# A change to a kernel

A Trainium2 kernel in Tile for eight cores. Each change is traced through the code before it is run; then its result is given, and at the end why.

## The inputs

From the reference program:

~~~python
kernel_name = 'mk_flamingo_gated_d1_seqx_r4_f548e4'
~~~

The reference program's inputs, by name, type and shape, before any split over the cores:

~~~text
x: bfloat16 [8, 256, 1024]
ctx_4096: bfloat16 [8, 256, 1024]
g_xattn: bfloat16 [1]
g_ffn: bfloat16 [1]
L0_xattn_Wt: bfloat16 [256, 256]
L0_xattn_Wp: bfloat16 [256, 256]
L0_xattn_Wg: bfloat16 [256, 256]
L0_xattn_Wz: bfloat16 [256, 32]
L0_xattn_gn_w: bfloat16 [256]
L0_xattn_gn_b: bfloat16 [256]
L0_ffn_W_base: bfloat16 [1024, 1024]
L0_ffn_b_base: bfloat16 [1024]
L0_ffn_W_router: bfloat16 [8, 1024]
L0_ffn_A_stack: bfloat16 [8, 16, 1024]
L0_ffn_B_stack: bfloat16 [8, 1024, 16]
~~~

## The kernel

This version passes the check below.

~~~python
import concourse.bass as bass
from concourse import mybir
from concourse.masks import make_identity
from concourse.libnrt import PhysicalAddress, logical_to_physical_core_id, get_dma_mask_from_physical
F32 = mybir.dt.float32
BF = mybir.dt.bfloat16
ALU = mybir.AluOpType
ACT = mybir.ActivationFunctionType
EPS = 1e-5
AXES = ("core_a", "core_b", "hbm")
def input_shard_spec():
    return {
        "x": (AXES, None, None),
        "ctx_4096": (AXES, None, None),
        "L0_ffn_W_base": (None, AXES),
        "L0_ffn_W_router": (None, AXES),
        "L0_ffn_A_stack": (None, None, AXES),
        "L0_ffn_B_stack": (None, AXES, None),
    }
def _route(arm):
    rank = arm.logical % 8
    base = arm.logical - rank
    tgt = logical_to_physical_core_id(base, 0, trn_type="TRN2")
    pa = PhysicalAddress.from_phys(tgt, node_id=0)
    masks = {
        r: get_dma_mask_from_physical(logical_to_physical_core_id(base + r, 0, trn_type="TRN2"), tgt)
        for r in range(1, 8)
    }
    return rank, pa, masks, sum(bin(m).count("1") for m in masks.values())
def kernel(tc, ins, outs):
    nc = tc.nc
    out = outs[0]
    V, S, G, T = nc.vector, nc.scalar, nc.gpsimd, nc.tensor
    E = mybir.EngineType
    with (
        tc.sbuf_pool(name="sb", bufs=1) as sb,
        tc.sbuf_pool(name="junk", bufs=2) as jk,
        tc.psum_pool(name="pZ", bufs=1) as ps_z,
        tc.psum_pool(name="pG", bufs=2) as ps_g,
        tc.psum_pool(name="pP", bufs=2) as ps_p,
        tc.psum_pool(name="pC", bufs=2) as ps_c,
        tc.manual_schedule(engines={E.PE, E.DVE, E.Activation, E.Pool, E.SP}),
    ):
        def tile(shape, dt, name):
            return sb.tile(shape, dt, name=name)
        x = [tile([128, 1024], BF, f"x{h}") for h in range(2)]
        c = [tile([128, 1024], BF, f"c{h}") for h in range(2)]
        wp = tile([128, 2, 256], BF, "wp")
        wg = tile([128, 2, 256], BF, "wg")
        wt = tile([128, 2, 256], BF, "wt")
        wz = tile([128, 2, 32], BF, "wz")
        wn = [tile([128, 4, 128], BF, f"wn{n}") for n in range(2)]
        an = tile([128, 128], BF, "an")
        rn = tile([8, 128], BF, "rn")
        bn = tile([128, 8, 16], BF, "bn")
        gg = tile([128, 2], BF, "gg")
        gnw = tile([128, 2], BF, "gnw")
        gnb = tile([128, 2], BF, "gnb")
        bbr = tile([1, 1024], BF, "bbr")
        wnv = ins["L0_ffn_W_base"].rearrange("(n b p) d -> n p b d", n=2, p=128)
        nc.sync.dma_start(out=x[0][:], in_=ins["x"][0, 0:128, :])
        nc.scalar.dma_start(out=gg[:, 0:1], in_=ins["g_xattn"][None, :].to_broadcast([128, 1]))
        nc.scalar.dma_start(out=gg[:, 1:2], in_=ins["g_ffn"][None, :].to_broadcast([128, 1]))
        nc.sync.dma_start(out=x[1][:], in_=ins["x"][0, 128:256, :])
        nc.scalar.dma_start(out=wz[:], in_=ins["L0_xattn_Wz"].rearrange("(h p) c -> p h c", p=128))
        nc.scalar.dma_start(out=bbr[:], in_=ins["L0_ffn_b_base"][None, :])
        nc.sync.dma_start(out=wp[:], in_=ins["L0_xattn_Wp"].rearrange("(h p) c -> p h c", p=128))
        nc.sync.dma_start(out=wg[:], in_=ins["L0_xattn_Wg"].rearrange("(h p) c -> p h c", p=128))
        nc.sync.dma_start(out=c[0][:], in_=ins["ctx_4096"][0, 0:128, :])
        nc.sync.dma_start(out=wt[:], in_=ins["L0_xattn_Wt"].rearrange("(h p) c -> p h c", p=128))
        nc.sync.dma_start(out=c[1][:], in_=ins["ctx_4096"][0, 128:256, :])
        nc.sync.dma_start(out=wn[0][:], in_=wnv[0])
        nc.sync.dma_start(out=an[:], in_=ins["L0_ffn_A_stack"].rearrange("e r d -> (e r) d"))
        nc.sync.dma_start(out=rn[:], in_=ins["L0_ffn_W_router"][:, :])
        nc.sync.dma_start(out=wn[1][:], in_=wnv[1])
        nc.sync.dma_start(out=bn[:], in_=ins["L0_ffn_B_stack"].rearrange("e p r -> p e r"))
        da = tile([128, 1], F32, "da")
        V.memset(da[:], 0.0)
        dz = tile([128, 512], BF, "dz")
        V.memset(dz[:], 0.0)
        S.activation(da[:], da[:], ACT.Exp)
        ident = tile([128, 128], BF, "ident")
        make_identity(nc, ident[:])
        G.dma_start(out=gnw[:], in_=ins["L0_xattn_gn_w"].rearrange("(h p) -> p h", p=128), allow_slow_non_contiguous=True)
        G.dma_start(out=gnb[:], in_=ins["L0_xattn_gn_b"].rearrange("(h p) -> p h", p=128), allow_slow_non_contiguous=True)
        ones = tile([128, 128], F32, "ones")
        onesn = tile([128, 128], F32, "onesn")
        V.memset(ones[:], 0.0)
        for g in range(4):
            V.memset(ones[32 * g:32 * g + 32, 32 * g:32 * g + 32], 1.0)
        V.tensor_scalar(onesn[:], ones[:], 1.0 / 32768, None, op0=ALU.mult)
        m8 = [tile([128, 8], F32, f"m8_{h}") for h in range(2)]
        for h in range(2):
            V.memset(m8[h][:], 3.0e38)
        mhalf = tile([128, 1], F32, "mhalf")
        V.memset(mhalf[:], -0.5)
        epsc = tile([128, 1], F32, "epsc")
        V.memset(epsc[:], EPS)
        onesr = tile([1, 128], BF, "onesr")
        V.memset(onesr[:], 1.0)
        zp, gp, pp, po, ph = {}, {}, {}, {}, {}
        def hsl(h):
            return slice(h * 128, (h + 1) * 128)
        def nsl(n):
            return slice(n * 512, (n + 1) * 512)
        def warm(dst, n):
            for _ in range(n):
                T.matmul(dst, lhsT=dz[:, 0:128], rhs=dz[:], start=True, stop=True)
        gp[0, 0] = ps_g.tile([128, 512], F32, name="pg")
        gp[0, 1] = ps_g.tile([128, 512], F32, name="pg")
        warm(gp[0, 0][:], 5)
        thb = tile([128, 1024], BF, "thb")
        th = tile([128, 2], F32, "th")
        th32 = tile([128, 1], F32, "th32")
        S.activation(th[:], gg[:], ACT.Tanh)
        for n in range(2):
            pbb = ps_c.tile([128, 512], F32, name="pt")
            T.matmul(pbb[:], lhsT=onesr[:], rhs=bbr[:, nsl(n)], start=True, stop=True)
            S.activation(thb[:, nsl(n)], pbb[:], ACT.Copy, scale=th[:, 1:2])
        warm(gp[0, 0][:], 2)
        stx = [tile([128, 2, 6], F32, f"stx{h}") for h in range(2)]
        mv = [tile([128, 2], F32, f"mv{h}") for h in range(2)]
        rs = [tile([128, 1], F32, f"rs{h}") for h in range(2)]
        mhl = [tile([128, 2], BF, f"mhl{h}") for h in range(2)]
        wpT = [tile([128, 256], BF, f"wpT{h}") for h in range(2)]
        wgT = tile([128, 2, 256], BF, "wgT")
        wph = [tile([128, 256], BF, f"wph{j}") for j in range(2)]
        wpl = [tile([128, 256], BF, f"wpl{j}") for j in range(2)]
        wzT = tile([128, 2, 32], BF, "wzT")
        bd = tile([128, 2, 128], BF, "bd")
        wztT = tile([128, 2, 256], BF, "wztT")
        gw = tile([128, 2], F32, "gw")
        gb = tile([128, 2], F32, "gb")
        def rsqrt_x(h):
            G.tensor_tensor(rs[h][:], rs[h][:], mhalf[:], op=ALU.pow)
        def transpose_w(w, pt):
            for j in range(2):
                for h in range(2):
                    T.transpose(pt[:, j, h * 128:(h + 1) * 128], w[:, h, j * 128:(j + 1) * 128], ident[:])
        V.transpose(wzT[:], wz[:])
        for h in range(2):
            V.tensor_tensor(
                bd[:, h, :].rearrange("p (g o) -> p g o", g=4),
                wzT[:, h:h + 1, :].to_broadcast([128, 4, 32]),
                ones[:].rearrange("p (g o) -> p g o", g=4), op=ALU.mult)
        V.tensor_scalar(th32[:], th[:, 1:2], 32.0, None, op0=ALU.mult)
        V.bn_stats(stx[0][:, 0, :], x[0][:, nsl(0)])
        V.bn_stats(stx[0][:, 1, :], x[0][:, nsl(1)])
        V.bn_stats(stx[1][:, 0, :], x[1][:, nsl(0)])
        V.bn_aggr(mv[0][:], stx[0][:])
        V.bn_stats(stx[1][:, 1, :], x[1][:, nsl(1)])
        V.tensor_scalar(rs[0][:], mv[0][:, 1:2], EPS, None, op0=ALU.add)
        rsqrt_x(0)
        V.bn_aggr(mv[1][:], stx[1][:])
        V.tensor_copy(mhl[0][:, 0:1], mv[0][:, 0:1])
        V.tensor_scalar(rs[1][:], mv[1][:, 1:2], EPS, None, op0=ALU.add)
        rsqrt_x(1)
        G.tensor_scalar(gw[:], gnw[:], th[:, 0:1], None, op0=ALU.mult)
        G.tensor_scalar(gb[:], gnb[:], th[:, 0:1], None, op0=ALU.mult)
        pt = ps_c.tile([128, 2, 256], BF, name="pt")
        transpose_w(wp, pt)
        for j in range(2):
            S.copy(wpT[j][:], pt[:, j, :])
        pt = ps_c.tile([128, 2, 256], BF, name="pt")
        transpose_w(wg, pt)
        S.activation(wph[0][:], wpT[0][:], ACT.Copy, scale=rs[0][:])
        S.copy(wgT[:], pt[:])
        V.tensor_copy(mhl[1][:, 0:1], mv[1][:, 0:1])
        V.scalar_tensor_tensor(wpl[0][:], wpT[0][:], rs[0][:], wph[0][:], op0=ALU.mult, op1=ALU.subtract)
        for h in range(2):
            V.tensor_tensor(mhl[h][:, 1:2], mv[h][:, 0:1], mhl[h][:, 0:1], op=ALU.subtract)
        V.tensor_scalar(wph[1][:], wpT[1][:], rs[1][:], None, op0=ALU.mult)
        V.scalar_tensor_tensor(wpl[1][:], wpT[1][:], rs[1][:], wph[1][:], op0=ALU.mult, op1=ALU.subtract)
        warm(gp[0, 0][:], 4)
        pt = ps_c.tile([128, 2, 256], F32, name="pt")
        for j in range(2):
            for h in range(2):
                T.matmul(pt[:, j, h * 128:(h + 1) * 128], lhsT=wt[:, h, j * 128:(j + 1) * 128], rhs=bd[:, h, :], start=True, stop=True)
        rec = [[tile([128, 8, 512], BF, f"rec{h}{n}") for n in range(2)] for h in range(2)]
        payA = tile([128, 648], BF, "payA")
        payB = tile([128, 640], BF, "payB")
        RA = tile([128, 8, 648], BF, "RA")
        RB = tile([128, 8, 640], BF, "RB")
        xr = [tile([128, 1024], BF, f"xr{h}") for h in range(2)]
        z = [tile([128, 1024], BF, f"z{h}") for h in range(2)]
        xrs = [tile([128, 1], F32, f"xrs{h}") for h in range(2)]
        sta = [[tile([128, 1], F32, f"sta{h}{n}") for n in range(2)] for h in range(2)]
        stz = [tile([128, 2], F32, f"stz{h}") for h in range(2)]
        gs = [[tile([128, 512], F32, f"gs{h}{n}") for n in range(2)] for h in range(2)]
        u = [[tile([128, 512], BF, f"u{h}{n}") for n in range(2)] for h in range(2)]
        x2c = [[tile([128, 512], BF, f"x2c{h}{n}") for n in range(2)] for h in range(2)]
        x2f = [[tile([128, 512], BF, f"x2f{h}{n}") for n in range(2)] for h in range(2)]
        x2T = [[tile([128, 4, 128], BF, f"x2T{h}{n}") for n in range(2)] for h in range(2)]
        r2 = [tile([128, 1], F32, f"r2_{h}") for h in range(2)]
        r2t = [tile([128, 1], F32, f"r2t_{h}") for h in range(2)]
        hT = [tile([128, 128], BF, f"hT{h}") for h in range(2)]
        pm = tile([128, 2], F32, "pm")
        names = "muez nvar nmzr nmxr k1 k2 t e rg agw s bias mean2".split()
        sm = [{k: tile([128, 2 if k == "muez" else 1], F32, f"{k}{h}") for k in names} for h in range(2)]
        def mm_g(h, n):
            if (h, n) not in gp:
                gp[h, n] = ps_g.tile([128, 512], F32, name="pg")
            for j in range(2):
                T.matmul(gp[h, n][:], lhsT=wgT[:, j, hsl(h)], rhs=c[j][:, nsl(n)], start=j == 0, stop=j == 1)
            S.copy(gs[h][n][:], gp[h, n][:])
        def mm_z(h):
            zp[h] = ps_z.tile([128, 1024], F32, name="pz")
            for n in range(2):
                for j in range(2):
                    T.matmul(zp[h][:, nsl(n)], lhsT=wztT[:, j, hsl(h)], rhs=c[j][:, nsl(n)], start=j == 0, stop=j == 1)
        def z_copy(h):
            S.activation(z[h][:], zp[h][:], ACT.Identity, accum_out=stz[h][:, 0:1])
        def z_square(h):
            jz = jk.tile([128, 1024], BF, name="jz")
            S.activation(jz[:], zp[h][:], ACT.Square, accum_out=stz[h][:, 1:2])
        def mm_pm():
            pmp = ps_c.tile([128, 2], F32, name="pt")
            for h in range(2):
                seq = [(w, j, i) for j in range(2) for w in (wph, wpl) for i in range(2)]
                for k, (w, j, i) in enumerate(seq):
                    T.matmul(pmp[:, h:h + 1], lhsT=w[j][:, hsl(h)], rhs=mhl[j][:, i:i + 1], start=k == 0, stop=k == 7)
            V.tensor_copy(pm[:], pmp[:])
        def mm_p(h, n, part=range(4)):
            if 0 in part:
                pp[h, n] = ps_p.tile([128, 512], F32, name="pp")
            for i, (w, j) in enumerate((w, j) for j in range(2) for w in (wph, wpl)):
                if i in part:
                    T.matmul(pp[h, n][:], lhsT=w[j][:, hsl(h)], rhs=x[j][:, nsl(n)], start=i == 0, stop=i == 3)
        def att_row(h, n):
            jp = jk.tile([128, 512], BF, name="jp")
            V.scalar_tensor_tensor(jp[:], pp[h, n][:], pm[:, h:h + 1], gs[h][n][:], op0=ALU.subtract, op1=ALU.mult, accum_out=sta[h][n][:])
        def residual(h):
            V.scalar_tensor_tensor(xr[h][:], c[h][:], th[:, 0:1], x[h][:], op0=ALU.mult, op1=ALU.add, accum_out=xrs[h][:])
        def z_group(h):
            m = sm[h]
            gz = ps_c.tile([128, 2], F32, name="pt")
            T.matmul(gz[:], lhsT=onesn[:], rhs=stz[h][:], start=True, stop=True)
            V.tensor_copy(m["muez"][:], gz[:])
            V.tensor_scalar(m["nmzr"][:], stz[h][:, 0:1], -1.0 / 1024, None, op0=ALU.mult)
            V.scalar_tensor_tensor(m["nvar"][:], m["muez"][:, 0:1], m["muez"][:, 0:1], m["muez"][:, 1:2], op0=ALU.mult, op1=ALU.subtract)
        def center(h):
            V.tensor_scalar(sm[h]["nmxr"][:], xrs[h][:], -1.0 / 1024, None, op0=ALU.mult)
        ga = {}
        def att_sum(h):
            ga[h] = ps_p.tile([128, 1], F32, name="pp")
            for n in range(2):
                T.matmul(ga[h][:], lhsT=ones[:], rhs=sta[h][n][:], start=n == 0, stop=n == 1)
        def att_group(h):
            m = sm[h]
            V.tensor_scalar(m["t"][:], ga[h][:], m["nvar"][:], -1.0, op0=ALU.mult, op1=ALU.mult)
            V.scalar_tensor_tensor(m["e"][:], ga[h][:], m["t"][:], epsc[:], op0=ALU.mult, op1=ALU.add)
            G.tensor_tensor(m["rg"][:], m["e"][:], mhalf[:], op=ALU.pow)
            V.tensor_tensor(m["agw"][:], ga[h][:], gw[:, h:h + 1], op=ALU.mult)
            V.scalar_tensor_tensor(m["k1"][:], m["nmzr"][:], -1.0, m["muez"][:, 0:1], op0=ALU.mult, op1=ALU.subtract)
            V.tensor_tensor(m["k2"][:], gb[:, h:h + 1], m["nmxr"][:], op=ALU.subtract)
        ss = [[tile([128, 1], F32, f"ss{h}{n}") for n in range(2)] for h in range(2)]
        def scale_shift(h):
            m = sm[h]
            V.tensor_tensor(m["s"][:], m["agw"][:], m["rg"][:], op=ALU.mult)
            V.scalar_tensor_tensor(m["bias"][:], m["s"][:], m["nmzr"][:], m["nmxr"][:], op0=ALU.mult, op1=ALU.add)
            for n in range(2):
                V.tensor_scalar(u[h][n][:], z[h][:, nsl(n)], m["s"][:], m["bias"][:], op0=ALU.mult, op1=ALU.add)
            for n in range(2):
                V.tensor_tensor(x2c[h][n][:], u[h][n][:], xr[h][:, nsl(n)], op=ALU.add)
            V.scalar_tensor_tensor(m["mean2"][:], m["s"][:], m["k1"][:], m["k2"][:], op0=ALU.mult, op1=ALU.add)
        def x2_transpose(h, n):
            px = ps_c.tile([128, 512], BF, name="pt")
            for k in range(4):
                T.transpose(px[:, k * 128:(k + 1) * 128], x2c[h][n][:, k * 128:(k + 1) * 128], ident[:])
            V.tensor_copy(x2T[h][n][:].rearrange("p k t -> p (k t)"), px[:])
        def norm2_sum(h):
            for n in range(2):
                jq = jk.tile([128, 512], BF, name="jq")
                S.activation(jq[:], x2c[h][n][:], ACT.Square, accum_out=ss[h][n][:])
        def norm2(h):
            G.tensor_scalar(ss[h][0][:], ss[h][0][:], ss[h][1][:], 1024 * EPS, op0=ALU.add, op1=ALU.add)
            G.tensor_tensor(r2[h][:], ss[h][0][:], mhalf[:], op=ALU.pow)
            G.tensor_tensor(r2t[h][:], r2[h][:], th32[:], op=ALU.mult)
        def add_back(h, n):
            V.scalar_tensor_tensor(x2f[h][n][:], x2c[h][n][:], sm[h]["mean2"][:], thb[:, nsl(n)], op0=ALU.add, op1=ALU.add)
        def mm_router(h):
            ph[h] = ps_c.tile([128, 136], F32, name="pt")
            for k in range(8):
                T.matmul(ph[h][:], lhsT=x2T[h][k // 4][:, k % 4, :], rhs=RA[:, k, 512:648], start=k == 0, stop=k == 7)
        def mm_base(h, n):
            po[h, n] = ps_g.tile([128, 512], F32, name="pg")
            for k in range(8):
                T.matmul(po[h, n][:], lhsT=x2T[h][k // 4][:, k % 4, :], rhs=(RA, RB)[n][:, k, 0:512], start=k == 0, stop=False)
        hw = [tile([128, 128], BF, f"hw{h}") for h in range(2)]
        mx = [tile([128, 8], F32, f"mx{h}") for h in range(2)]
        mr = [tile([128, 8], F32, f"mr{h}") for h in range(2)]
        dl = [tile([128, 8], F32, f"dl{h}") for h in range(2)]
        ex = [tile([128, 8], F32, f"ex{h}") for h in range(2)]
        cmb = [tile([128, 8], F32, f"cmb{h}") for h in range(2)]
        den = [tile([128, 1], F32, f"den{h}") for h in range(2)]
        def top2(h):
            lg = ph[h][:, 128:136]
            V.max(mx[h][:], lg)
            V.tensor_copy(m8[h][:, 0:2], mx[h][:, 0:2])
            V.tensor_scalar(dl[h][:], lg, mx[h][:, 0:1], 32.0, op0=ALU.subtract, op1=ALU.mult)
            V.match_replace(mr[h][:], in_to_replace=m8[h][:], in_values=lg, imm_value=-3.0e38)
            S.activation(ex[h][:], dl[h][:], ACT.Exp, scale=r2[h][:])
        def combine(h):
            V.scalar_tensor_tensor(cmb[h][:], mr[h][:], -2.9e38, ex[h][:], op0=ALU.is_le, op1=ALU.mult, accum_out=den[h][:])
            V.reciprocal(den[h][:], den[h][:])
            V.scalar_tensor_tensor(hw[h][:].rearrange("p (e r) -> p e r", e=8), ph[h][:, 0:128].rearrange("p (e r) -> p e r", e=8),
                                   den[h][:], cmb[h][:].unsqueeze(2).to_broadcast([128, 8, 16]), op0=ALU.mult, op1=ALU.mult)
        def hw_transpose(h):
            pl = ps_c.tile([128, 128], BF, name="pt")
            T.transpose(pl[:], hw[h][:], ident[:])
            V.tensor_copy(hT[h][:], pl[:])
        def mm_lora(h, n):
            T.matmul(po[h, n][:], lhsT=hT[h][:], rhs=RB[:, 4 * n:4 * n + 4, 512:640], start=False, stop=True)
        def output(cc, h, n):
            ot = tile([128, 512], BF, f"ot{h}{n}")
            V.scalar_tensor_tensor(ot[:], po[h, n][:], r2t[h][:], x2f[h][n][:], op0=ALU.mult, op1=ALU.add)
            for arm in tc.SwitchCoreId([E.Pool, E.SP], n=128):
                rank, pa, masks, total = _route(arm)
                rows, ns = hsl(h), nsl(n)
                if rank == 0:
                    nc.sync.dma_start(out=out[0, rows, ns], in_=ot[:])
                    cc.wait_inc(cc.sems[2 * h + n], total, acquire=[rec[h][n][:]])
                    nc.sync.dma_start(out=out[1:8, rows, ns].rearrange("b p d -> p b d"), in_=rec[h][n][:, 1:8, :])
                else:
                    cc.remote_dma(rec[h][n][:, rank, :], ot[:], remote_sem=cc.sems[2 * h + n],
                                  pid=pa.pnc, routing_id=pa.rid, dma_engine_mask=masks[rank])
        S.copy(wztT[:], pt[:])
        mm_g(0, 0)
        mm_g(0, 1)
        residual(0)
        mm_z(0)
        z_copy(0)
        pw = ps_c.tile([128, 648], BF, name="pt")
        for b in range(4):
            T.transpose(pw[:, b * 128:(b + 1) * 128], wn[0][:, b, :], ident[:])
        T.transpose(pw[:, 512:640], an[:], ident[:])
        T.transpose(pw[:, 640:648], rn[:], ident[0:8, 0:8])
        V.tensor_copy(payA[:], pw[:])
        mm_pm()
        mm_p(0, 0)
        mm_p(0, 1)
        z_square(0)
        att_row(0, 0)
        mm_g(1, 0)
        pw = ps_c.tile([128, 640], BF, name="pt")
        for b in range(4):
            T.transpose(pw[:, b * 128:(b + 1) * 128], wn[1][:, b, :], ident[:])
        T.transpose(pw[:, 512:640], bn[:].rearrange("p e r -> p (e r)"), ident[:])
        S.copy(payB[:, 0:512], pw[:, 0:512])
        S.activation(payB[:, 512:640], pw[:, 512:640], ACT.Copy, scale=2.0)
        att_row(0, 1)
        with tc.collective(replica_groups=[list(range(8))],
                           shared_outs=[RA[:], RB[:]] + [rec[h][n][:] for h in range(2) for n in range(2)], sems=6) as cc:
            incA = cc.remote_dma_broadcast_einops(RA[:], payA[:], remote_sem=cc.sems[4], repeat="R p f -> S p R f")
            z_group(0)
            center(0)
            att_sum(0)
            att_group(0)
            incB = cc.remote_dma_broadcast_einops(RB[:], payB[:], remote_sem=cc.sems[5], repeat="R p f -> S p R f")
            cc.wait_inc(cc.sems[4], incA, acquire=[RA[:]])
            cc.wait_inc(cc.sems[5], incB, acquire=[RB[:]])
            mm_g(1, 1)
            mm_p(1, 0)
            mm_z(1)
            scale_shift(0)
            x2_transpose(0, 0)
            x2_transpose(0, 1)
            norm2_sum(0)
            norm2(0)
            z_copy(1)
            mm_p(1, 1, (0, 1))
            mm_router(0)
            mm_p(1, 1, (2, 3))
            att_row(1, 0)
            top2(0)
            z_square(1)
            att_row(1, 1)
            combine(0)
            mm_base(0, 0)
            hw_transpose(0)
            add_back(0, 0)
            mm_lora(0, 0)
            output(cc, 0, 0)
            z_group(1)
            att_sum(1)
            residual(1)
            center(1)
            att_group(1)
            mm_base(0, 1)
            mm_lora(0, 1)
            add_back(0, 1)
            output(cc, 0, 1)
            scale_shift(1)
            x2_transpose(1, 0)
            x2_transpose(1, 1)
            norm2_sum(1)
            norm2(1)
            mm_router(1)
            add_back(1, 0)
            top2(1)
            mm_base(1, 0)
            combine(1)
            hw_transpose(1)
            mm_lora(1, 0)
            output(cc, 1, 0)
            add_back(1, 1)
            mm_base(1, 1)
            mm_lora(1, 1)
            output(cc, 1, 1)
~~~

## The check

Each version is built for the chip and then run in the instruction-level simulator with its race detector on. The run must end, and the outputs must be finite and agree with the reference within bounds. A version can fail by a data race, a semaphore race, a deadlock, NaN or inf, wrong values, a read of memory that it has not written, or a refusal by the build. The simulator fills memory that was never written with NaN and refuses most reads of bytes that still belong to an earlier tile. Tile gives a tile its slot at its first write; tiles of one tag take their slots in the order in which the code first writes them, while other ready work may be reordered; a deadlock over slots is found when the kernel is built.

## Change 1, to the kernel above

~~~diff
--- before.py
+++ after.py
@@ -57,30 +57,30 @@
         gnw = tile([128, 2], BF, "gnw")
         gnb = tile([128, 2], BF, "gnb")
         bbr = tile([1, 1024], BF, "bbr")
-        wnv = ins["L0_ffn_W_base"].rearrange("(n b p) d -> n p b d", n=2, p=128)
-        nc.sync.dma_start(out=x[0][:], in_=ins["x"][0, 0:128, :])
-        nc.scalar.dma_start(out=gg[:, 0:1], in_=ins["g_xattn"][None, :].to_broadcast([128, 1]))
-        nc.scalar.dma_start(out=gg[:, 1:2], in_=ins["g_ffn"][None, :].to_broadcast([128, 1]))
-        nc.sync.dma_start(out=x[1][:], in_=ins["x"][0, 128:256, :])
-        nc.scalar.dma_start(out=wz[:], in_=ins["L0_xattn_Wz"].rearrange("(h p) c -> p h c", p=128))
-        nc.scalar.dma_start(out=bbr[:], in_=ins["L0_ffn_b_base"][None, :])
-        nc.sync.dma_start(out=wp[:], in_=ins["L0_xattn_Wp"].rearrange("(h p) c -> p h c", p=128))
-        nc.sync.dma_start(out=wg[:], in_=ins["L0_xattn_Wg"].rearrange("(h p) c -> p h c", p=128))
-        nc.sync.dma_start(out=c[0][:], in_=ins["ctx_4096"][0, 0:128, :])
-        nc.sync.dma_start(out=wt[:], in_=ins["L0_xattn_Wt"].rearrange("(h p) c -> p h c", p=128))
-        nc.sync.dma_start(out=c[1][:], in_=ins["ctx_4096"][0, 128:256, :])
-        nc.sync.dma_start(out=wn[0][:], in_=wnv[0])
-        nc.sync.dma_start(out=an[:], in_=ins["L0_ffn_A_stack"].rearrange("e r d -> (e r) d"))
-        nc.sync.dma_start(out=rn[:], in_=ins["L0_ffn_W_router"][:, :])
-        nc.sync.dma_start(out=wn[1][:], in_=wnv[1])
-        nc.sync.dma_start(out=bn[:], in_=ins["L0_ffn_B_stack"].rearrange("e p r -> p e r"))
         da = tile([128, 1], F32, "da")
         V.memset(da[:], 0.0)
         dz = tile([128, 512], BF, "dz")
         V.memset(dz[:], 0.0)
         S.activation(da[:], da[:], ACT.Exp)
+        wnv = ins["L0_ffn_W_base"].rearrange("(n b p) d -> n p b d", n=2, p=128)
+        nc.sync.dma_start(out=x[0][:], in_=ins["x"][0, 0:128, :])
+        nc.scalar.dma_start(out=wz[:], in_=ins["L0_xattn_Wz"].rearrange("(h p) c -> p h c", p=128))
+        nc.sync.dma_start(out=x[1][:], in_=ins["x"][0, 128:256, :])
+        nc.scalar.dma_start(out=wg[:], in_=ins["L0_xattn_Wg"].rearrange("(h p) c -> p h c", p=128))
+        nc.sync.dma_start(out=wp[:], in_=ins["L0_xattn_Wp"].rearrange("(h p) c -> p h c", p=128))
+        nc.sync.dma_start(out=c[0][:], in_=ins["ctx_4096"][0, 0:128, :])
+        nc.sync.dma_start(out=c[1][:], in_=ins["ctx_4096"][0, 128:256, :])
+        nc.sync.dma_start(out=wt[:], in_=ins["L0_xattn_Wt"].rearrange("(h p) c -> p h c", p=128))
+        nc.sync.dma_start(out=an[:], in_=ins["L0_ffn_A_stack"].rearrange("e r d -> (e r) d"))
+        nc.sync.dma_start(out=rn[:], in_=ins["L0_ffn_W_router"][:, :])
+        nc.sync.dma_start(out=wn[0][:], in_=wnv[0])
+        nc.sync.dma_start(out=wn[1][:], in_=wnv[1])
+        nc.sync.dma_start(out=bn[:], in_=ins["L0_ffn_B_stack"].rearrange("e p r -> p e r"))
+        nc.sync.dma_start(out=bbr[:], in_=ins["L0_ffn_b_base"][None, :])
         ident = tile([128, 128], BF, "ident")
         make_identity(nc, ident[:])
+        G.dma_start(out=gg[:, 0:1], in_=ins["g_xattn"][None, :].to_broadcast([128, 1]))
+        G.dma_start(out=gg[:, 1:2], in_=ins["g_ffn"][None, :].to_broadcast([128, 1]))
         G.dma_start(out=gnw[:], in_=ins["L0_xattn_gn_w"].rearrange("(h p) -> p h", p=128), allow_slow_non_contiguous=True)
         G.dma_start(out=gnb[:], in_=ins["L0_xattn_gn_b"].rearrange("(h p) -> p h", p=128), allow_slow_non_contiguous=True)
         ones = tile([128, 128], F32, "ones")
@@ -108,16 +108,10 @@
                 T.matmul(dst, lhsT=dz[:, 0:128], rhs=dz[:], start=True, stop=True)
         gp[0, 0] = ps_g.tile([128, 512], F32, name="pg")
         gp[0, 1] = ps_g.tile([128, 512], F32, name="pg")
-        warm(gp[0, 0][:], 5)
+        warm(gp[0, 0][:], 9)
         thb = tile([128, 1024], BF, "thb")
         th = tile([128, 2], F32, "th")
         th32 = tile([128, 1], F32, "th32")
-        S.activation(th[:], gg[:], ACT.Tanh)
-        for n in range(2):
-            pbb = ps_c.tile([128, 512], F32, name="pt")
-            T.matmul(pbb[:], lhsT=onesr[:], rhs=bbr[:, nsl(n)], start=True, stop=True)
-            S.activation(thb[:, nsl(n)], pbb[:], ACT.Copy, scale=th[:, 1:2])
-        warm(gp[0, 0][:], 2)
         stx = [tile([128, 2, 6], F32, f"stx{h}") for h in range(2)]
         mv = [tile([128, 2], F32, f"mv{h}") for h in range(2)]
         rs = [tile([128, 1], F32, f"rs{h}") for h in range(2)]
@@ -137,49 +131,52 @@
             for j in range(2):
                 for h in range(2):
                     T.transpose(pt[:, j, h * 128:(h + 1) * 128], w[:, h, j * 128:(j + 1) * 128], ident[:])
-        V.transpose(wzT[:], wz[:])
-        for h in range(2):
-            V.tensor_tensor(
-                bd[:, h, :].rearrange("p (g o) -> p g o", g=4),
-                wzT[:, h:h + 1, :].to_broadcast([128, 4, 32]),
-                ones[:].rearrange("p (g o) -> p g o", g=4), op=ALU.mult)
-        V.tensor_scalar(th32[:], th[:, 1:2], 32.0, None, op0=ALU.mult)
         V.bn_stats(stx[0][:, 0, :], x[0][:, nsl(0)])
         V.bn_stats(stx[0][:, 1, :], x[0][:, nsl(1)])
+        V.bn_aggr(mv[0][:], stx[0][:])
         V.bn_stats(stx[1][:, 0, :], x[1][:, nsl(0)])
-        V.bn_aggr(mv[0][:], stx[0][:])
-        V.bn_stats(stx[1][:, 1, :], x[1][:, nsl(1)])
         V.tensor_scalar(rs[0][:], mv[0][:, 1:2], EPS, None, op0=ALU.add)
         rsqrt_x(0)
+        V.bn_stats(stx[1][:, 1, :], x[1][:, nsl(1)])
+        V.tensor_copy(mhl[0][:, 0:1], mv[0][:, 0:1])
         V.bn_aggr(mv[1][:], stx[1][:])
-        V.tensor_copy(mhl[0][:, 0:1], mv[0][:, 0:1])
+        V.transpose(wzT[:], wz[:])
         V.tensor_scalar(rs[1][:], mv[1][:, 1:2], EPS, None, op0=ALU.add)
         rsqrt_x(1)
-        G.tensor_scalar(gw[:], gnw[:], th[:, 0:1], None, op0=ALU.mult)
-        G.tensor_scalar(gb[:], gnb[:], th[:, 0:1], None, op0=ALU.mult)
         pt = ps_c.tile([128, 2, 256], BF, name="pt")
         transpose_w(wp, pt)
         for j in range(2):
             S.copy(wpT[j][:], pt[:, j, :])
         pt = ps_c.tile([128, 2, 256], BF, name="pt")
         transpose_w(wg, pt)
+        S.activation(th[:], gg[:], ACT.Tanh)
         S.activation(wph[0][:], wpT[0][:], ACT.Copy, scale=rs[0][:])
         S.copy(wgT[:], pt[:])
+        G.tensor_scalar(gw[:], gnw[:], th[:, 0:1], None, op0=ALU.mult)
+        G.tensor_scalar(gb[:], gnb[:], th[:, 0:1], None, op0=ALU.mult)
+        for h in range(2):
+            V.tensor_tensor(
+                bd[:, h, :].rearrange("p (g o) -> p g o", g=4),
+                wzT[:, h:h + 1, :].to_broadcast([128, 4, 32]),
+                ones[:].rearrange("p (g o) -> p g o", g=4), op=ALU.mult)
         V.tensor_copy(mhl[1][:, 0:1], mv[1][:, 0:1])
         V.scalar_tensor_tensor(wpl[0][:], wpT[0][:], rs[0][:], wph[0][:], op0=ALU.mult, op1=ALU.subtract)
+        V.tensor_scalar(wph[1][:], wpT[1][:], rs[1][:], None, op0=ALU.mult)
         for h in range(2):
             V.tensor_tensor(mhl[h][:, 1:2], mv[h][:, 0:1], mhl[h][:, 0:1], op=ALU.subtract)
-        V.tensor_scalar(wph[1][:], wpT[1][:], rs[1][:], None, op0=ALU.mult)
         V.scalar_tensor_tensor(wpl[1][:], wpT[1][:], rs[1][:], wph[1][:], op0=ALU.mult, op1=ALU.subtract)
-        warm(gp[0, 0][:], 4)
+        V.tensor_scalar(th32[:], th[:, 1:2], 32.0, None, op0=ALU.mult)
+        warm(gp[0, 0][:], 6)
         pt = ps_c.tile([128, 2, 256], F32, name="pt")
         for j in range(2):
             for h in range(2):
                 T.matmul(pt[:, j, h * 128:(h + 1) * 128], lhsT=wt[:, h, j * 128:(j + 1) * 128], rhs=bd[:, h, :], start=True, stop=True)
         rec = [[tile([128, 8, 512], BF, f"rec{h}{n}") for n in range(2)] for h in range(2)]
-        payA = tile([128, 648], BF, "payA")
+        payR = tile([128, 136], BF, "payR")
+        payA = tile([128, 512], BF, "payA")
         payB = tile([128, 640], BF, "payB")
-        RA = tile([128, 8, 648], BF, "RA")
+        RR = tile([128, 8, 136], BF, "RR")
+        RA = tile([128, 8, 512], BF, "RA")
         RB = tile([128, 8, 640], BF, "RB")
         xr = [tile([128, 1024], BF, f"xr{h}") for h in range(2)]
         z = [tile([128, 1024], BF, f"z{h}") for h in range(2)]
@@ -194,7 +191,7 @@
         r2 = [tile([128, 1], F32, f"r2_{h}") for h in range(2)]
         r2t = [tile([128, 1], F32, f"r2t_{h}") for h in range(2)]
         hT = [tile([128, 128], BF, f"hT{h}") for h in range(2)]
-        pm = tile([128, 2], F32, "pm")
+        pm = [tile([128, 1], F32, f"pm{h}") for h in range(2)]
         names = "muez nvar nmzr nmxr k1 k2 t e rg agw s bias mean2".split()
         sm = [{k: tile([128, 2 if k == "muez" else 1], F32, f"{k}{h}") for k in names} for h in range(2)]
         def mm_g(h, n):
@@ -213,13 +210,12 @@
         def z_square(h):
             jz = jk.tile([128, 1024], BF, name="jz")
             S.activation(jz[:], zp[h][:], ACT.Square, accum_out=stz[h][:, 1:2])
-        def mm_pm():
-            pmp = ps_c.tile([128, 2], F32, name="pt")
-            for h in range(2):
-                seq = [(w, j, i) for j in range(2) for w in (wph, wpl) for i in range(2)]
-                for k, (w, j, i) in enumerate(seq):
-                    T.matmul(pmp[:, h:h + 1], lhsT=w[j][:, hsl(h)], rhs=mhl[j][:, i:i + 1], start=k == 0, stop=k == 7)
-            V.tensor_copy(pm[:], pmp[:])
+        def mm_pm(h):
+            pmp = ps_c.tile([128, 1], F32, name="pt")
+            seq = [(w, j, i) for j in range(2) for w in (wph, wpl) for i in range(2)]
+            for k, (w, j, i) in enumerate(seq):
+                T.matmul(pmp[:], lhsT=w[j][:, hsl(h)], rhs=mhl[j][:, i:i + 1], start=k == 0, stop=k == 7)
+            V.tensor_copy(pm[h][:], pmp[:])
         def mm_p(h, n, part=range(4)):
             if 0 in part:
                 pp[h, n] = ps_p.tile([128, 512], F32, name="pp")
@@ -228,7 +224,7 @@
                     T.matmul(pp[h, n][:], lhsT=w[j][:, hsl(h)], rhs=x[j][:, nsl(n)], start=i == 0, stop=i == 3)
         def att_row(h, n):
             jp = jk.tile([128, 512], BF, name="jp")
-            V.scalar_tensor_tensor(jp[:], pp[h, n][:], pm[:, h:h + 1], gs[h][n][:], op0=ALU.subtract, op1=ALU.mult, accum_out=sta[h][n][:])
+            V.scalar_tensor_tensor(jp[:], pp[h, n][:], pm[h][:], gs[h][n][:], op0=ALU.subtract, op1=ALU.mult, accum_out=sta[h][n][:])
         def residual(h):
             V.scalar_tensor_tensor(xr[h][:], c[h][:], th[:, 0:1], x[h][:], op0=ALU.mult, op1=ALU.add, accum_out=xrs[h][:])
         def z_group(h):
@@ -259,7 +255,10 @@
             V.tensor_tensor(m["s"][:], m["agw"][:], m["rg"][:], op=ALU.mult)
             V.scalar_tensor_tensor(m["bias"][:], m["s"][:], m["nmzr"][:], m["nmxr"][:], op0=ALU.mult, op1=ALU.add)
             for n in range(2):
-                V.tensor_scalar(u[h][n][:], z[h][:, nsl(n)], m["s"][:], m["bias"][:], op0=ALU.mult, op1=ALU.add)
+                if h == 0:
+                    V.tensor_scalar(u[h][n][:], z[h][:, nsl(n)], m["s"][:], m["bias"][:], op0=ALU.mult, op1=ALU.add)
+                else:
+                    S.activation(u[h][n][:], z[h][:, nsl(n)], ACT.Identity, bias=m["bias"][:], scale=m["s"][:])
             for n in range(2):
                 V.tensor_tensor(x2c[h][n][:], u[h][n][:], xr[h][:, nsl(n)], op=ALU.add)
             V.scalar_tensor_tensor(m["mean2"][:], m["s"][:], m["k1"][:], m["k2"][:], op0=ALU.mult, op1=ALU.add)
@@ -277,11 +276,14 @@
             G.tensor_tensor(r2[h][:], ss[h][0][:], mhalf[:], op=ALU.pow)
             G.tensor_tensor(r2t[h][:], r2[h][:], th32[:], op=ALU.mult)
         def add_back(h, n):
-            V.scalar_tensor_tensor(x2f[h][n][:], x2c[h][n][:], sm[h]["mean2"][:], thb[:, nsl(n)], op0=ALU.add, op1=ALU.add)
+            if h == 0:
+                V.scalar_tensor_tensor(x2f[h][n][:], x2c[h][n][:], sm[h]["mean2"][:], thb[:, nsl(n)], op0=ALU.add, op1=ALU.add)
+            else:
+                G.tensor_tensor(x2f[h][n][:], x2c[h][n][:], thb[:, nsl(n)], op=ALU.add)
         def mm_router(h):
             ph[h] = ps_c.tile([128, 136], F32, name="pt")
             for k in range(8):
-                T.matmul(ph[h][:], lhsT=x2T[h][k // 4][:, k % 4, :], rhs=RA[:, k, 512:648], start=k == 0, stop=k == 7)
+                T.matmul(ph[h][:], lhsT=x2T[h][k // 4][:, k % 4, :], rhs=RR[:, k, :], start=k == 0, stop=k == 7)
         def mm_base(h, n):
             po[h, n] = ps_g.tile([128, 512], F32, name="pg")
             for k in range(8):
@@ -308,12 +310,17 @@
         def hw_transpose(h):
             pl = ps_c.tile([128, 128], BF, name="pt")
             T.transpose(pl[:], hw[h][:], ident[:])
-            V.tensor_copy(hT[h][:], pl[:])
+            S.copy(hT[h][:], pl[:])
         def mm_lora(h, n):
             T.matmul(po[h, n][:], lhsT=hT[h][:], rhs=RB[:, 4 * n:4 * n + 4, 512:640], start=False, stop=True)
         def output(cc, h, n):
             ot = tile([128, 512], BF, f"ot{h}{n}")
-            V.scalar_tensor_tensor(ot[:], po[h, n][:], r2t[h][:], x2f[h][n][:], op0=ALU.mult, op1=ALU.add)
+            if h == 0:
+                V.scalar_tensor_tensor(ot[:], po[h, n][:], r2t[h][:], x2f[h][n][:], op0=ALU.mult, op1=ALU.add)
+            else:
+                v = jk.tile([128, 512], BF, name="v")
+                S.activation(v[:], po[h, n][:], ACT.Identity, bias=sm[h]["mean2"][:], scale=r2t[h][:])
+                V.tensor_tensor(ot[:], v[:], x2f[h][n][:], op=ALU.add)
             for arm in tc.SwitchCoreId([E.Pool, E.SP], n=128):
                 rank, pa, masks, total = _route(arm)
                 rows, ns = hsl(h), nsl(n)
@@ -324,45 +331,51 @@
                 else:
                     cc.remote_dma(rec[h][n][:, rank, :], ot[:], remote_sem=cc.sems[2 * h + n],
                                   pid=pa.pnc, routing_id=pa.rid, dma_engine_mask=masks[rank])
-        S.copy(wztT[:], pt[:])
+        gpt = pt
         mm_g(0, 0)
         mm_g(0, 1)
+        S.copy(wztT[:], gpt[:])
         residual(0)
+        pw = ps_c.tile([128, 136], BF, name="pt")
+        T.transpose(pw[:, 0:128], an[:], ident[:])
+        T.transpose(pw[:, 128:136], rn[:], ident[0:8, 0:8])
+        V.tensor_copy(payR[:], pw[:])
         mm_z(0)
         z_copy(0)
-        pw = ps_c.tile([128, 648], BF, name="pt")
-        for b in range(4):
-            T.transpose(pw[:, b * 128:(b + 1) * 128], wn[0][:, b, :], ident[:])
-        T.transpose(pw[:, 512:640], an[:], ident[:])
-        T.transpose(pw[:, 640:648], rn[:], ident[0:8, 0:8])
-        V.tensor_copy(payA[:], pw[:])
-        mm_pm()
+        mm_pm(0)
         mm_p(0, 0)
         mm_p(0, 1)
         z_square(0)
         att_row(0, 0)
+        pw = ps_c.tile([128, 512], BF, name="pt")
+        for b in range(4):
+            T.transpose(pw[:, b * 128:(b + 1) * 128], wn[0][:, b, :], ident[:])
+        S.copy(payA[:], pw[:])
         mm_g(1, 0)
-        pw = ps_c.tile([128, 640], BF, name="pt")
-        for b in range(4):
-            T.transpose(pw[:, b * 128:(b + 1) * 128], wn[1][:, b, :], ident[:])
-        T.transpose(pw[:, 512:640], bn[:].rearrange("p e r -> p (e r)"), ident[:])
-        S.copy(payB[:, 0:512], pw[:, 0:512])
-        S.activation(payB[:, 512:640], pw[:, 512:640], ACT.Copy, scale=2.0)
         att_row(0, 1)
         with tc.collective(replica_groups=[list(range(8))],
-                           shared_outs=[RA[:], RB[:]] + [rec[h][n][:] for h in range(2) for n in range(2)], sems=6) as cc:
-            incA = cc.remote_dma_broadcast_einops(RA[:], payA[:], remote_sem=cc.sems[4], repeat="R p f -> S p R f")
+                           shared_outs=[RR[:], RA[:], RB[:]] + [rec[h][n][:] for h in range(2) for n in range(2)], sems=7) as cc:
+            incR = cc.remote_dma_broadcast_einops(RR[:], payR[:], remote_sem=cc.sems[4], repeat="R p f -> S p R f")
+            incA = cc.remote_dma_broadcast_einops(RA[:], payA[:], remote_sem=cc.sems[5], repeat="R p f -> S p R f")
             z_group(0)
             center(0)
             att_sum(0)
             att_group(0)
-            incB = cc.remote_dma_broadcast_einops(RB[:], payB[:], remote_sem=cc.sems[5], repeat="R p f -> S p R f")
-            cc.wait_inc(cc.sems[4], incA, acquire=[RA[:]])
-            cc.wait_inc(cc.sems[5], incB, acquire=[RB[:]])
+            pw = ps_c.tile([128, 640], BF, name="pt")
+            for b in range(4):
+                T.transpose(pw[:, b * 128:(b + 1) * 128], wn[1][:, b, :], ident[:])
+            T.transpose(pw[:, 512:640], bn[:].rearrange("p e r -> p (e r)"), ident[:])
+            S.copy(payB[:, 0:512], pw[:, 0:512])
+            S.activation(payB[:, 512:640], pw[:, 512:640], ACT.Copy, scale=2.0)
+            incB = cc.remote_dma_broadcast_einops(RB[:], payB[:], remote_sem=cc.sems[6], repeat="R p f -> S p R f")
+            cc.wait_inc(cc.sems[4], incR, acquire=[RR[:]])
+            cc.wait_inc(cc.sems[5], incA, acquire=[RA[:]])
+            cc.wait_inc(cc.sems[6], incB, acquire=[RB[:]])
             mm_g(1, 1)
             mm_p(1, 0)
             mm_z(1)
             scale_shift(0)
+            mm_pm(1)
             x2_transpose(0, 0)
             x2_transpose(0, 1)
             norm2_sum(0)
@@ -378,32 +391,38 @@
             combine(0)
             mm_base(0, 0)
             hw_transpose(0)
+            for n in range(2):
+                pbb = ps_p.tile([128, 512], F32, name="pp")
+                T.matmul(pbb[:], lhsT=onesr[:], rhs=bbr[:, nsl(n)], start=True, stop=True)
+                S.activation(thb[:, nsl(n)], pbb[:], ACT.Copy, scale=th[:, 1:2])
             add_back(0, 0)
-            mm_lora(0, 0)
-            output(cc, 0, 0)
             z_group(1)
             att_sum(1)
+            mm_lora(0, 0)
+            att_group(1)
+            output(cc, 0, 0)
             residual(1)
             center(1)
-            att_group(1)
             mm_base(0, 1)
             mm_lora(0, 1)
+            scale_shift(1)
             add_back(0, 1)
             output(cc, 0, 1)
-            scale_shift(1)
+            add_back(1, 0)
+            wl = ps_c.tile([128, 512], F32, name="pt")
+            warm(wl[:], 6)
             x2_transpose(1, 0)
             x2_transpose(1, 1)
             norm2_sum(1)
             norm2(1)
+            add_back(1, 1)
             mm_router(1)
-            add_back(1, 0)
             top2(1)
             mm_base(1, 0)
             combine(1)
             hw_transpose(1)
             mm_lora(1, 0)
             output(cc, 1, 0)
-            add_back(1, 1)
             mm_base(1, 1)
             mm_lora(1, 1)
             output(cc, 1, 1)
~~~

### Trace

1. Hunks in order.
- Input DMAs: `da`, `dz` and the Exp move first; `wg` goes to the scalar queue, `bbr` to sync, `gg` to Pool.
- Warm counts: 5 to 9 and 4 to 6. The `thb` block leaves the start, and Tanh moves after `transpose_w(wg, pt)`.
- Vector prologue: reordered around `wzT`, `bd`, `th32`.
- Payload A is split: `payR`/`RR` 136 wide, `payA`/`RA` 512 wide.
- `pm` becomes two `[128, 1]` tiles, and `mm_pm` takes `h`.
- `scale_shift`, `add_back` and `output` get an h=1 form on ScalarE or Pool; new tag `v` in `jk`. `hw_transpose` evacuates by ScalarE.
- Main order: `gpt`, new "pt" generations, `sems=7`, the payB transposes inside the collective.
- Tail: `thb` built in `ps_p`, `att_group(1)` and `scale_shift(1)` moved up, `wl` warm added.

2. Are any inputs read before they are loaded? `gg` is written on Pool before `S.activation(th[:], gg[:], ACT.Tanh)` in program order. `gw`, `gb` and `th32` come after that Tanh. `wz` is loaded before `V.transpose(wzT[:], wz[:])`, and `bd` follows `wzT`. `bbr` is loaded long before the tail matmul. The DMA-to-engine waits are generated from those accesses. No name loses its writer here.

3. Vector prologue: `mv[0]` is aggregated after both `stx[0]` halves, and `mv[1]` after both `stx[1]` halves. `rs[1]` is written before `rsqrt_x(1)`. `wph[1]` is written before `wpl[1]`, and `mhl[h][:, 0:1]` before the subtraction that fills column 1. Every read has its write above it.

4. "pt" slots, two in `ps_c`. Generations up to pm1: wp, wg, `gpt`, payR, pm0, payA, gz0, payB, pm1. payR needs the wg slot, freed by `S.copy(wgT[:], pt[:])`, which is issued well before. pm0 needs the `gpt` slot, freed by `S.copy(wztT[:], gpt[:])`; on ScalarE that comes after the two `gs` copies, whose matmuls precede payR on TensorE. payA needs the payR slot, freed by VectorE's `payR` copy. gz0 needs pm0, freed by the `pm[0]` copy; payB needs payA, freed by ScalarE. None of those evacuations waits on a later TensorE instruction, so no cycle forms.

5. `mm_z(0)` reads `wztT`, written by the moved copy just above it. `mm_pm(0)` writes `pm[0]` before `att_row(0, 0)`. `mm_pm(1)` comes after `scale_shift(0)` and before `att_row(1, 0)`, so `pm[1]` is present there.

6. Broadcasts: `incR`, `incA`, `incB` use semaphores 4, 5, 6 with `sems=7`; outputs use `2 * h + n`, 0 to 3. Each has one wait, on its own total, acquiring its own tile. `mm_router` reads `RR[:, k, :]`, 136 columns, as `ph` has; `mm_base` reads `0:512` of `RA` or `RB`; `mm_lora` still reads `RB[:, ..., 512:640]`. Indices agree, and no semaphore is shared between two transfers.

7. "pp" slots, two in `ps_p`: pp00, pp01, ga0, pp10, pp11, pbb, pbb, ga1. ga0 needs pp00, released by `att_row(0, 0)`; pp10 needs pp01, released by `att_row(0, 1)`; pp11 needs ga0, released by VectorE's `att_group(0)`. The pbb pair needs pp10 and pp11, released by `att_row(1, 0)` and `att_row(1, 1)`, both issued before `combine(0)`. ga1 needs the first pbb, released by the ScalarE `thb` copy. That chain runs forward. Each `thb` half is written before `add_back(0, 0)`.

8. h=1 arithmetic: `x2f` now omits `mean2`, and `output` adds it through `bias=sm[h]["mean2"][:]` while scaling by `r2t`; the sum then equals po·r2t + mean2 + x2c + thb. The Pool `tensor_tensor` reads only SBUF tiles. The Trainium skill's page on PSUM forbids Pool any PSUM operand, and none is given. `S.copy(hT[h][:], pl[:])` reads PSUM on ScalarE, which that page allows. The new affine is sound.

9. The tail reorder, by half-1 scalars. Printed order after the change: `z_group(1)`, `att_sum(1)`, `mm_lora(0, 0)`, `att_group(1)`, `output(cc, 0, 0)`, `residual(1)`, `center(1)`. Does `att_group(1)` read anything that the later two write? Its last line is `V.tensor_tensor(m["k2"][:], gb[:, h:h + 1], m["nmxr"][:], op=ALU.subtract)`. With h=1 that reads `nmxr1`.

10. Who writes `nmxr1`? The only writer is `center`: `V.tensor_scalar(sm[h]["nmxr"][:], xrs[h][:], -1.0 / 1024, None, op0=ALU.mult)`. `z_group` writes `muez`, `nmzr` and `nvar`, not `nmxr`. For h=0 the order is `z_group(0)`, `center(0)`, `att_sum(0)`, `att_group(0)`, so `nmxr0` is written first. For h=1 the old order was `residual(1)`, `center(1)`, `att_group(1)`; now `att_group(1)` precedes both.

11. Could something else put bytes there? The tile is `sb.tile` with its own name `nmxr1`, in a pool of one buffer, with no memset. Could the scheduler move `center(1)` forward? Both instructions are on VectorE, which is among the engines of `tc.manual_schedule`, and dependencies follow the traced order: the read comes first, so the later write is a write after read and cannot become its producer. The `k2` subtraction therefore reads a tile with no earlier write on every schedule.

12. Other inputs of `att_group(1)`: `ga[1]` from `att_sum(1)`, whose `sta[1][n]` come from the att_rows; `nvar`, `nmzr`, `muez` from `z_group(1)`; `gw`, `gb`, `epsc`, `mhalf` from the prologue. All written. `scale_shift(1)` comes after `center(1)`, so its `bias` uses a good `nmxr1`; only `k2`, then `mean2`, then the h=1 output are tainted.

13. Remaining places. `scale_shift(1)` on ScalarE needs `s` and `bias` from VectorE just before it, and VectorE then waits for `u`; ScalarE has nothing earlier in its queue that needs that VectorE work. `wl` is written by six matmuls and read by none, so its slot is released after them. `add_back(1, n)` on Pool follows the `x2c` writes. Tag `v` adds 2 KiB per partition. Nothing here comes ahead of step 11.

14. Weighing: the semaphores, slots and new engine operands close. The certain fault is the `k2` subtraction, which reads `nmxr1` before `center(1)` has written it. NaN in the h=1 rows would be the consequence if the read were let through, but the unwritten read itself is met first. The forecast is a read of memory never written.

Verdict before the run: it reads memory that it has not written, or goes out of bounds (chance of passing: 3 in 100).

### Result

The version read memory that it had not written, or went out of bounds.

~~~text
concourse.bass_interp.WorkerFailure: Worker process crashed during simulation: 1 (exit code 1), 2 (exit code 1), 4 (exit code 1), 5 (exit code 1), 7 (exit code 1), 8 (exit code 1)
Worker 1 raised RuntimeError: Attempt to read data for sbuf tensor nmxr1_326 (id: 122) accessed memory that's uninitialized
(The other workers' errors are in this exception's `raised`, and on stderr.)
~~~

## Trying a fix

Steps 9 to 11 found this fault: the message's `nmxr1_326` is the tile `nmxr1`, which `att_group(1)` reads for `k2` before `center(1)`. A repair must put `center(1)`, and the `residual(1)` that gives it `xrs[1]`, above `att_group(1)`.

~~~diff
--- before.py
+++ after.py
@@ -400,8 +400,8 @@
             att_sum(1)
             mm_lora(0, 0)
+            residual(1)
+            center(1)
             att_group(1)
             output(cc, 0, 0)
-            residual(1)
-            center(1)
             mm_base(0, 1)
             mm_lora(0, 1)
~~~

`residual(1)` needs only `c[1]`, `th` and `x[1]`, all written early, so `xrs1` and `nmxr1` precede the `k2` read. No PSUM slot, semaphore or tile is added; `output(cc, 0, 0)` still follows `mm_lora(0, 0)`, and no TensorE instruction ahead of it waits for the moved VectorE work. `scale_shift(1)` stays early. What remains is a fault that the stopped run hid, most plausibly extra bf16 rounding through `v`; the slot chains appear to close. Chance of passing: 90 in 100.

The patched version passed the check.

The run confirms that, with `center(1)` ahead of `att_group(1)`, the whole program passes the check; it was not run on a chip. The patch cures the fault, but "A repair must put" is too strong: moving just the `k2` line below `center(1)`, before `mean2` in `scale_shift`, would also do. The patch gives up running the rest of `att_group(1)` and VectorE's part of `output(cc, 0, 0)` ahead of `residual(1)`.

## Why change 1 failed

The deciding rule is the code's program order: a tile without a memset holds no defined value until its one writer has run, and a later write cannot supply an earlier read. The passing kernel protected half 1 by the order `residual(1)`, `center(1)`, `att_group(1)`.

A chip would be harmed too, by the code itself (not run): the subtraction would take whatever bytes lay there, and through `k2` and `mean2` they would enter every h=1 output row.

The trace in hindsight. The forecast was right, and for the true cause, found in steps 9 to 11. One side remark is false. Step 6 says "no semaphore is shared between two transfers", but rank 0's `cc.sems[2 * h + n]` gathers `cc.remote_dma` from seven ranks, and each broadcast slot is raised by all eight senders; this does not touch the fault. The slot chains of steps 4 and 7 and the 2 KiB of tag `v` recount correctly. A deadlock over slots is found when the kernel is built, and this version was built before it crashed in the simulator. The crash left semaphores and the h=1 arithmetic open; the patched version keeps them as the change made them and passed the check, so no second fault was hidden behind the first there.

To carry over. When a helper call is moved earlier, list every tile that its body reads, including ones not needed until later, and check that each per-half writer still precedes it for that half.
